# A change to a kernel

A Trainium2 kernel in raw Bass. Each change is traced through the code before it is run; then its result is given, and at the end why.

## The inputs

The reference program's inputs, by name, type and shape:

~~~text
x: float32 [8, 128, 256]
ctx_2048: float32 [8, 128, 256]
mask_BxS2_bf1: bool [8, 128]
L0_xattn_Wq: float32 [256, 256]
L0_xattn_bq: float32 [256]
L0_xattn_Wkv: float32 [256, 512]
L0_xattn_bkv: float32 [512]
L0_xattn_Wp: float32 [256, 256]
L0_xattn_bp: float32 [256]
L0_ffn_gate_w: float32 [8, 256]
L0_ffn_gate_proj_w: float32 [8, 176, 256]
L0_ffn_up_proj_w: float32 [8, 176, 256]
L0_ffn_down_proj_w: float32 [8, 256, 176]
L0_ffn_shared_gate_proj_w: float32 [704, 256]
L0_ffn_shared_up_proj_w: float32 [704, 256]
L0_ffn_shared_down_proj_w: float32 [256, 704]
L0_ffn_shared_expert_gate_w: float32 [1, 256]
L1_ffn_gate_weight: float32 [32, 256]
L1_ffn_gate_up_proj: float32 [32, 192, 256]
L1_ffn_down_proj: float32 [32, 256, 96]
L1_ffn_similarity: float32 [32, 32]
L2_xattn_ln_w: float32 [256]
L2_xattn_ln_b: float32 [256]
L2_xattn_wq: float32 [2048, 256]
L2_xattn_wq_scale: float32 []
L2_xattn_q_in_scale: float32 [256]
L2_xattn_wqx: float32 [2048, 256]
L2_xattn_wqx_scale: float32 []
L2_xattn_qx_in_scale: float32 [256]
L2_xattn_wk: float32 [1024, 256]
L2_xattn_wk_scale: float32 []
L2_xattn_k_in_scale: float32 [256]
L2_xattn_wv: float32 [1024, 256]
L2_xattn_wv_scale: float32 []
L2_xattn_v_in_scale: float32 [256]
L2_xattn_w_kv_x: float32 [2048, 256]
L2_xattn_qln_w: float32 [128]
L2_xattn_qln_b: float32 [128]
L2_xattn_kln_w: float32 [128]
L2_xattn_kln_b: float32 [128]
L2_xattn_qxln_w: float32 [128]
L2_xattn_qxln_b: float32 [128]
L2_xattn_kxln_w: float32 [128]
L2_xattn_kxln_b: float32 [128]
L2_xattn_wproj: float32 [256, 4096]
L2_xattn_proj_w_scale: float32 []
L2_xattn_proj_in_scale: float32 []
L2_xattn_proj_smooth: float32 [4096]
L2_ffn_Wg: float32 [8, 256, 256]
L2_ffn_Wu: float32 [8, 256, 256]
L2_ffn_Wd: float32 [8, 256, 256]
L2_ffn_Wr: float32 [256, 8]
L2_ffn_temperature: float32 [1]
L3_xattn_Wq: float32 [256, 256]
L3_xattn_Wk: float32 [256, 64]
L3_xattn_Wv: float32 [256, 64]
L3_xattn_Wo: float32 [256, 256]
L3_ffn_router_weight: float32 [64, 256]
L3_ffn_gate_up_proj: float32 [64, 256, 192]
L3_ffn_down_proj: float32 [64, 96, 256]
~~~

## The kernel

This version passes the check below. Parts that the changes do not touch are left out, as marked.

~~~python
from contextlib import ExitStack
import numpy as np
import concourse.bass as bass
from concourse import mybir
F32 = mybir.dt.float32
BF16 = mybir.dt.bfloat16
I16 = mybir.dt.int16
I32 = mybir.dt.int32
U8 = mybir.dt.uint8
U32 = mybir.dt.uint32
ALU = mybir.AluOpType
ACT = mybir.ActivationFunctionType
AX = mybir.AxisListType.X
P = 128
D = 256
KD = D // P
# ... lines 17 to 19 left out
HALF = 512
class Program:
# ... lines 22 to 27 left out
    def credit(self, eng, sem, n):
        cell = self.credits[:, self.n_credits:self.n_credits + 1]
        self.n_credits += 1
        if eng is self.nc.scalar:
            eng.activation(cell, self.ident[:, 0:1], ACT.Copy).then_inc(sem, n)
        else:
            eng.memset(cell, 0.0).then_inc(sem, n)
    def sb(self, name, shape, dt=F32):
        return self.ctx.enter_context(self.nc.sbuf_tensor(name, shape, dt))
# ... lines 37 to 41 left out
    v, piece, heads = pg.nc.vector, 1024, 8
    ch = Chain(None, pg.sem("l2_mean_steps"))
    def beside(dve, c):
        ch.eng = dve
        def mean(dst, rows):
            ch.link(v.tensor_reduce(dst, rows, AX, ALU.add))
            return v.tensor_scalar(dst, dst, heads / piece, None, ALU.mult)
        if c < 6 or 12 <= c < 16:
            half, (i, k) = (0, divmod(c, KD)) if c < 6 else (1, divmod(c - 10, KD))
            if half == 0:
                dve.wait_ge(pg.l2_w_in, 16 * 3)
            else:
                dve.wait_ge(pg.l2_rest_in, 16)
            rows = pg.l2_raw[:, k, i * piece:(i + 1) * piece].rearrange("p (h d) -> p h d", h=heads)
            mean(pg.l2_means[:, half, k, i * heads:(i + 1) * heads], rows).then_inc(pg.l2_mean_in, 1)
        elif c in (16, 18):
            k = (c - 16) // 2
            rows = pg.l2_wx[:, k, 0:piece].rearrange("p (h d) -> p h d", h=heads)
            dst = pg.l2_means[:, 1, k, 0:heads]
            ch.link(mean(dst, rows))
            ch.link(v.tensor_tensor(rows, rows, dst.unsqueeze(2).to_broadcast([P, heads, piece // heads]), ALU.subtract))
    return beside
def l2_split(pg, pool):
    g, piece, heads = pg.nc.gpsimd, 1024, 8
    ch, rest_in, centred = Chain(pool, pg.sem("l2_split_steps")), pg.l2_rest_in, 0
    pool.wait_ge(pg.l2_w_in, 16 * 3)
    for half, sets in enumerate((((K_, 0, 1), (Q_, 1024, 2)), ((V_, 0, 1), (QX, 1024, 2)))):
        if half:
            pool.dma_start(pg.l2_raw[:], pg.dram["l2_w"][:, :, 3072:6144]).then_inc(rest_in, 16)
            pool.wait_ge(rest_in, 16)
        for which, base, n in sets:
            for i in range(n):
                for k in range(KD):
                    at, c = base + i * piece, which * KD + k
                    raw = pg.l2_raw[:, k, at:at + piece]
                    if which == V_:
                        ch.link(g.tensor_scalar(raw, raw, pg.l2_in_scale[:, c:c + 1], None, ALU.mult))
                    else:
                        centred += 1
                        pool.wait_ge(pg.l2_mean_in, centred)
                        for h in range(heads):
                            at_h, m = at + h * P, at // P + h
                            ch.add(g.tensor_scalar(pg.l2_raw[:, k, at_h:at_h + P], pg.l2_raw[:, k, at_h:at_h + P], pg.l2_means[:, half, k, m:m + 1],
                                                   pg.l2_in_scale[:, c:c + 1], ALU.subtract, ALU.mult))
                        ch.wait()
                    for part in range(3):
                        out = pg.l2_w3[:, part, k, 3072 * half + at:3072 * half + at + piece]
                        ch.link(g.tensor_copy(out, raw))
                        if part < 2:
                            ch.link(g.tensor_tensor(raw, raw, out, ALU.subtract))
def clear_semaphores(pg):
    pg.nc.clear_and_free_semaphores(pg.sems)
    pg.sems = []
    pg.nc.all_engine_barrier()
def setup(pg):
    nc = pg.nc
    pg.x = pg.sb("x_res", [P, B, D])
    pg.xn = pg.sb("x_norm", [P, B, D])
    pg.xnT = pg.sb("x_normT", [P, KD, T])
    pg.ident = pg.sb("ident", [P, P])
    pg.identb = pg.sb("identb", [P, P], BF16)
    pg.credits, pg.n_credits = pg.sb("credits", [P, 64]), 0
    pg.zero_row = pg.sb("zero_row", [P, D])
    pg.ctxt = pg.sb("ctx_tok", [P, B, D])
    pg.ctxT = pg.sb("ctxT", [P, KD, T])
    pg.x_in, pg.ctx_in, pg.id_set = (pg.sem(n) for n in ("x_in", "ctx_in", "id_set"))
    id0 = pg.sem("id_zero")
    with ExitStack() as st:
        block = st.enter_context(nc.Block())
        @block.sync
        def _(sp):
            for half in (slice(0, B // 2), slice(B // 2, B)):
                sp.dma_start(pg.x[:, half, :], pg.dram["x"][half].rearrange("b p d -> p b d")).then_inc(pg.x_in, 16)
            sp.dma_start(pg.ctxt[:], pg.dram["ctx"].rearrange("b p d -> p b d")).then_inc(pg.ctx_in, 16)
        @block.gpsimd
        def _(pool):
            nc.gpsimd.memset(pg.ident[:], 0.0).then_inc(id0, 1)
            nc.gpsimd.memset(pg.identb[:], 0.0).then_inc(id0, 1)
            pool.wait_ge(id0, 2)
            for m in (pg.ident, pg.identb):
# ... lines 122 to 127 stand in the diff
        pg.sem(f"{name}_{n}") for n in ("stats", "meanvar", "vareps", "sd", "rstd", "negmean", "xn_act", "xn_dve", "turned", "kept"))
    PAIRS, GROUP = B // 2, B // 2
    with ExitStack() as st:
        stats = st.enter_context(nc.sbuf_tensor(f"{name}_st", [P, B, 6], F32))
        mv = st.enter_context(nc.sbuf_tensor(f"{name}_mv", [P, B, 2], F32))
        rs = st.enter_context(nc.sbuf_tensor(f"{name}_rs", [P, 3, B], F32))
        nb = st.enter_context(nc.sbuf_tensor(f"{name}_nb", [P, GROUP], F32))
        ps = [[st.enter_context(nc.psum_tensor(f"{name}_ps{i}{k}", [P, 2 * P], F32)) for k in range(KD)] for i in range(PAIRS)]
        block = st.enter_context(nc.Block())
        low, high = slice(0, GROUP), slice(GROUP, B)
        if preload is not None:
            @block.sync
            def _(sp):
                preload(sp)
        @block.vector
        def _(dve):
            v = nc.vector
            def spread(tiles):
                for t in tiles:
                    v.bn_stats(stats[:, t, :], src[:, t, :]).then_inc(stats_in, 1)
            def moments(group, tiles):
                for t in tiles:
                    dve.wait_ge(stats_in, t + 1)
                    v.bn_aggr(mv[:, t, :], stats[:, t, :]).then_inc(mean_in, 1)
                dve.wait_ge(mean_in, tiles[-1] + 1)
                if twice:
                    v.tensor_scalar(rs[:, 0, group], mv[:, group, 1], 1.0 + LN_EPS, LN_EPS ** 2, ALU.mult, ALU.add).then_inc(var_in, 1)
                else:
                    v.tensor_scalar(rs[:, 0, group], mv[:, group, 1], LN_EPS, None, ALU.add).then_inc(var_in, 1)
            if name == "l0xn":
                dve.wait_ge(pg.x_in, 16 * 2)
            spread(range(0, 4))
            moments(low, range(0, 4))
            spread(range(4, 6))
            dve.wait_ge(sd_in, 1)
            v.reciprocal(rs[:, 2, low], rs[:, 1, low]).then_inc(rs_in, 1)
            dve.wait_ge(rs_in, 1)
            v.scalar_tensor_tensor(out=nb[:], in0=mv[:, low, 0], scalar=-1.0, in1=rs[:, 2, low], op0=ALU.mult, op1=ALU.mult).then_inc(nb_in, 1)
            spread(range(6, 8))
            moments(high, range(4, 8))
            dve.wait_ge(sd_in, 2)
            v.reciprocal(rs[:, 2, high], rs[:, 1, high]).then_inc(rs_in, 1)
            dve.wait_ge(rs_in, 2)
            for t in range(GROUP, B):
                v.tensor_scalar(pg.xn[:, t, :], src[:, t, :], mv[:, t, 0:1], rs[:, 2, t:t + 1], ALU.subtract, ALU.mult).then_inc(xn_dve, 1)
            for i in range(PAIRS):
                dve.wait_ge(turned, 2 * i + 2)
                v.tensor_copy(pg.xnT[:, 1, 2 * i * P:2 * (i + 1) * P], ps[i][1][:]).then_inc(kept, 1)
        @block.scalar
        def _(act):
            s = nc.scalar
            def centre(t):
                s.activation(pg.xn[:, t, :], src[:, t, :], ACT.Identity, scale=rs[:, 2, t:t + 1], bias=nb[:, t:t + 1]).then_inc(xn_act, 1)
            act.wait_ge(var_in, 1)
            s.activation(rs[:, 1, low], rs[:, 0, low], ACT.Sqrt).then_inc(sd_in, 1)
            act.wait_ge(nb_in, 1)
            for t in range(3):
                centre(t)
            act.wait_ge(var_in, 2)
            s.activation(rs[:, 1, high], rs[:, 0, high], ACT.Sqrt).then_inc(sd_in, 1)
            centre(3)
            for i in range(PAIRS):
                act.wait_ge(turned, 2 * i + 1)
# ... lines 191 to 196 stand in the diff
                        t = 2 * i + j
                        if k == 0:
                            if t < GROUP:
                                pe.wait_ge(xn_act, t + 1)
                            else:
# ... lines 202 to 207 stand in the diff
    def __init__(self, eng, sem):
        self.eng, self.sem, self.n, self.base = eng, sem, 0, 0
    def add(self, ins):
        self.n += 1
        ins.then_inc(self.sem, 1)
    def wait(self):
        self.eng.wait_ge(self.sem, self.base + self.n)
    def link(self, ins):
        self.add(ins)
        self.wait()
def ffn_block(pg, name, E, rows, scratch, weights, n_chunks, ahead, tiles, segments, pool_last, allocate, pool_prog, act_prog, vector_prog, pe_prog,
              sp_prog=None, beside=None):
    nc = pg.nc
    moving = isinstance(tiles, int)
    SW, SH = ahead + 2, ahead + 1
    w, w_in = pg.expert_w, pg.expert_w_in
    class R:
        pass
    r = R()
    r.name, r.E, r.pg = name, E, pg
    r.w, r.w_in = pg.router_w, pg.router_w_in
    r.logits, r.steps, r.route, r.turned, r.kept, r.stored, r.consts, r.act_done, r.vec_done, r.pe_done, r.const_steps, r.const_in = (
        pg.sem(f"{name}r_{s}") for s in ("logits", "steps", "route", "turned", "kept", "stored", "consts",
                                         "act_done", "vec_done", "pe_done", "const_steps", "const_in"))
    route_in = [pg.sem(f"{name}e_route_in{j}") for j in range(2)]
    gu_done, silu_done, copied, early_done, mul_done, routed, downs, y_done, added = (
        pg.sem(f"{name}e_{n}") for n in ("gu_done", "silu_done", "copied", "early_done", "mul_done", "routed", "downs", "y_done", "added"))
    with ExitStack() as st:
        def sb(m, shape, dt=F32):
            return st.enter_context(nc.sbuf_tensor(f"{name}r_{m}", shape, dt))
        n_logits = r.w.shape[2]
        r.io = sb("iota", [P, E])
        r.ex = sb("ex", [P, B, E])
        r.cw = sb("cw", [P, B, rows])
        r.best = sb("best", [P, B, 8])
        r.at = sb("at", [P, B, 8], U32)
        r.atf = sb("atf", [P, B, 8])
        r.small = sb("small", [P, 4, B])
        h = st.enter_context(nc.sbuf_tensor(f"{name}e_h", [P, SH, T], F32))
        r.cwT = h[0:rows, ahead, :]
        sil = st.enter_context(nc.sbuf_tensor(f"{name}e_sil", [P, 2, HALF], F32))
        upc = st.enter_context(nc.sbuf_tensor(f"{name}e_up", [P, 2, HALF], F32))
        if name == "l1":
            route = pg.ctxt[:].rearrange("p (a b) d -> p a (b d)", a=2)
        else:
            route = st.enter_context(nc.sbuf_tensor(f"{name}e_route", [P, 2, T], F32))[:]
        y = st.enter_context(nc.psum_tensor(f"{name}e_y", [P, B, D], F32))
        gu = [st.enter_context(nc.psum_tensor(f"{name}e_gu{i}", [P, 2, HALF], F32)) for i in range(2)]
        def bank(i):
            return y[:, 2 * i:2 * i + 2, :].rearrange("p a d -> p (a d)")
        r.lg = bank(0).rearrange("p (b e) -> p b e", e=64)
        r.tp = r.ot = [bank(1), bank(2)]
        r.rows = [bank(3), bank(0)]
        allocate(r, sb)
        block = st.enter_context(nc.Block())
        early = 2 * ahead
        def cols(n):
            return slice((n % 2) * HALF, (n % 2 + 1) * HALF)
        def route_of(c):
            if moving:
                turn = c // 3
                return turn % 2, turn // 2
            at = 0
            for j, count in enumerate(segments):
                at += count
                if c < at:
                    return j, 0
        @block.sync
        def _(sp):
            def spread(at, n):
                return scratch[at:at + n, :].unsqueeze(1).to_broadcast([n, P // n, T])
            def turn_in(turn):
                if turn >= 2:
                    sp.wait_ge(routed, 2 * 3 * (turn - 1))
                sp.dma_start(route[:, turn % 2, :], spread(turn * tiles, tiles)).then_inc(route_in[turn % 2], 16)
            if sp_prog:
                sp_prog(r, sp)
            sp.wait_ge(r.kept, 2)
            sp.dma_start(scratch, r.cwT).then_inc(r.stored, 16)
            sp.wait_ge(r.stored, 16)
            if moving:
                turn_in(0)
                turn_in(1)
            else:
                for j, (at, n) in enumerate(tiles):
                    sp.dma_start(route[:, j, :], spread(at, n)).then_inc(route_in[j], 16)
            for c in range(SW, n_chunks):
                if moving and (c - SW + 1) % 3 == 0:
                    turn_in((c - SW + 1) // 3 + 1)
                sp.wait_ge(downs, c - SW + 1)
                sp.dma_start(w[:, c % SW, :], weights[c]).then_inc(w_in[c % SW], 16)
        @block.gpsimd
        def _(pool):
            pool_prog(r, pool)
            for n in range(early):
                pool.wait_ge(copied, n + 1)
                pool.wait_ge(silu_done, n + 1)
                nc.gpsimd.tensor_tensor(h[:, n // 2, cols(n)], sil[:, n % 2, :], upc[:, n % 2, :], ALU.mult).then_inc(early_done, 1)
            if pool_last:
                pool_last(pg, pool)
        @block.tensor
        def _(pe):
            def up(n):
                c, half = divmod(n, 2)
                pe.wait_ge(w_in[c % SW], 16 * (c // SW) + 16)
                if n >= 2 and n - 2 < early:
                    pe.wait_ge(copied, n - 1)
                    pe.wait_ge(silu_done, n - 1)
                elif n >= 2:
                    pe.wait_ge(mul_done, n - 2 - early + 1)
                for m in range(2):
                    for k in range(KD):
                        last = nc.tensor.matmul(gu[half][:, m, :], w[:, c % SW, (2 * k + m) * P:(2 * k + m + 1) * P],
                                                pg.xnT[:, k, cols(n)], start=(k == 0), stop=(k == KD - 1))
                last.then_inc(gu_done, 1)
            def down(c):
                pe.wait_ge(routed, 2 * c + 2)
                for t in range(B):
                    last = nc.tensor.matmul(y[:, t, :], h[:, c % SH, t * P:(t + 1) * P], w[:, c % SW, WG:CHUNK],
                                            start=(c == 0 and t % 2 == 0), stop=False, skip_group_check=True)
                    if c == n_chunks - 1 and t % 2:
                        last.then_inc(y_done, 1)
                if c < n_chunks - 1:
                    last.then_inc(downs, 1)
            filled = [0]
            def fill(n):
                for _ in range(n):
                    up(filled[0])
                    filled[0] += 1
            r.fill_pe = fill
            pe.wait_ge(r.w_in, 16)
            for t in range(B):
                for k in range(KD):
                    last = nc.tensor.matmul(r.lg[:, t, 0:n_logits], pg.xnT[:, k, t * P:(t + 1) * P], r.w[:, k, :],
                                            start=(k == 0), stop=(k == KD - 1))
            last.then_inc(r.logits, 1)
            pe_prog(r, pe)
            pe.wait_ge(r.route, 1)
            for g in range(2):
                for i in range(4):
                    last = nc.tensor.transpose(r.tp[g][0:rows, i * P:(i + 1) * P], r.cw[:, 4 * g + i, :], pg.ident[:])
                last.then_inc(r.turned, 1)
            fill(early - filled[0])
            pe.wait_ge(r.kept, 2)
            for c in range(n_chunks):
                if c + ahead < n_chunks:
# ... lines 354 to 359 stand in the diff
            filled = [0]
            def silu(n):
                act.wait_ge(gu_done, n + 1)
                if 2 <= n < early + 2:
                    act.wait_ge(early_done, n - 1)
                if n < early:
                    s.activation(upc[:, n % 2, :], gu[n % 2][:, 1, :], ACT.Copy).then_inc(copied, 1)
                s.activation(sil[:, n % 2, :], gu[n % 2][:, 0, :], ACT.Silu).then_inc(silu_done, 1)
            def fill(n):
                for _ in range(n):
                    silu(filled[0])
                    filled[0] += 1
            r.fill_act = fill
            act_prog(r, act)
            for g in range(2):
                act.wait_ge(r.turned, g + 1)
                s.activation(r.cwT[:, g * HALF:(g + 1) * HALF], r.tp[g][0:rows, :], ACT.Copy).then_inc(r.kept, 1)
            for n in range(filled[0], 2 * n_chunks):
                silu(n)
        @block.vector
        def _(dve):
            v = nc.vector
            vector_prog(r, dve, Chain(dve, r.steps))
            def multiply(n):
                c = n // 2
                dve.wait_ge(silu_done, n + 1)
                if n % 2 == 0 and c >= SH:
                    dve.wait_ge(downs, c - SH + 1)
                v.tensor_tensor(h[:, c % SH, cols(n)], sil[:, n % 2, :], gu[n % 2][:, 1, :], ALU.mult).then_inc(mul_done, 1)
            def weigh(c):
                buf, use = route_of(c)
                dve.wait_ge(route_in[buf], 16 * use + 16)
                for n in (2 * c, 2 * c + 1):
                    if n < early:
                        dve.wait_ge(early_done, n + 1)
                    else:
                        dve.wait_ge(mul_done, n - early + 1)
                    v.tensor_tensor(h[:, c % SH, cols(n)], h[:, c % SH, cols(n)], route[:, buf, cols(n)], ALU.mult).then_inc(routed, 1)
            for c in range(n_chunks):
                weigh(c)
                if c + ahead < n_chunks:
                    multiply(2 * (c + ahead))
                    multiply(2 * (c + ahead) + 1)
                if beside:
                    beside(dve, c)
            for b in range(4):
                dve.wait_ge(y_done, b + 1)
                v.tensor_tensor(pg.x[:, 2 * b:2 * b + 2, :], pg.x[:, 2 * b:2 * b + 2, :], y[:, 2 * b:2 * b + 2, :], ALU.add).then_inc(added, 1)
            dve.wait_ge(added, 4)
def soft_vector(r, dve, ch):
    v, E = r.pg.nc.vector, r.E
    wide = [P, B, E]
    ch.link(v.tensor_reduce(r.small[:, 0, :], r.lg[:, :, 0:E], AX, ALU.max))
    v.tensor_tensor(r.ex[:], r.lg[:, :, 0:E], r.small[:, 0, :].unsqueeze(2).to_broadcast(wide), ALU.subtract).then_inc(r.vec_done, 1)
    dve.wait_ge(r.act_done, 2)
    ch.link(v.tensor_reduce(r.small[:, 1, :], r.ex[:], AX, ALU.add))
    ch.link(v.reciprocal(r.small[:, 2, :], r.small[:, 1, :]))
    ch.link(v.tensor_tensor(r.ex[:], r.ex[:], r.small[:, 2, :].unsqueeze(2).to_broadcast(wide), ALU.mult))
def best_vector(r, ch, src):
    v = r.pg.nc.vector
    for t in range(B):
        ch.add(v.max(r.best[:, t, :], src[:, t, :]))
    ch.wait()
    for t in range(B):
        ch.add(v.max_index(r.at[:, t, :], r.best[:, t, :], src[:, t, :]))
    ch.wait()
    ch.link(v.tensor_copy(r.atf[:], r.at[:]))
def two_best(r, dve, ch, src, one):
    v = r.pg.nc.vector
    wide = [P, B, r.E]
    best_vector(r, ch, src)
    dve.wait_ge(r.consts, 1)
    for j in range(2):
        ch.add(v.tensor_tensor(one[:, j], r.io[:].unsqueeze(1).to_broadcast(wide), r.atf[:, :, j:j + 1].to_broadcast(wide), ALU.is_equal))
    ch.wait()
    ch.link(v.tensor_tensor(one[:, 0], one[:, 0], one[:, 1], ALU.add))
def iota_pool(r, pool):
    r.pg.nc.gpsimd.iota(r.io[:], [[1, r.E]], 0, 0, allow_small_or_imprecise_dtypes=True).then_inc(r.consts, 1)
def exp_scalar(r, act):
    act.wait_ge(r.vec_done, 1)
# ... lines 440 to 458 left out
def router_l1(pg, scratch, *args):
# ... lines 460 to 481 left out
    def pe_prog(r, pe):
        r.fill_pe(2)
        pe.wait_ge(r.vec_done, 2)
        for g in range(2):
            for i in range(4):
                last = nc.tensor.transpose(r.ot[g][:, i * P:(i + 1) * P],
                                           r.one[:, 4 * g + i, S:K, :].rearrange("p k e -> p (k e)"), pg.ident[:])
# ... lines 489 to 614 left out
def attention_l1(pg):
# ... lines 616 to 621 left out
    with ExitStack() as st:
        def sb(m, shape, dt=F32):
            return st.enter_context(nc.sbuf_tensor(f"l1x_{m}", shape, dt))
        def psum(m, shape, dt=F32):
            return st.enter_context(nc.psum_tensor(f"l1x_{m}", shape, dt))
# ... lines 627 to 637 left out
        on = sb("on", [P, 2, D])
# ... lines 639 to 689 left out
        def _(pe):
            def score(q, pr):
                b, par = divmod(q, 2)
                ps = freed(pe, "s", q, pr)
# ... lines 694 to 696 left out
                for mh in range(2):
                    for jj in range(2):
                        rows = slice(32 * (2 * pr + jj), 32 * (2 * pr + jj) + 32)
                        last = nc.tensor.matmul(ps[:, jj, mh * D:(mh + 1) * D], qm[rows, par, b, mh * P:(mh + 1) * P], cb[rows, par, b, :],
                                                start=True, stop=True)
                last.then_inc(scores, 1)
            def turn_max(q):
# ... lines 704 to 706 left out
                for mh in range(2):
                    last = nc.tensor.transpose(nmT[:, mh * P:(mh + 1) * P], nm[:, q % 2, mh, :], pg.ident[:])
                last.then_inc(nm_turned, 1)
            def shift(q, pr):
                b, par = divmod(q, 2)
                ps = freed(pe, "t", q, pr)
                if pr == 0:
                    pe.wait_ge(augmented, q + 1)
                for nh in range(2):
                    for jj in range(2):
                        rows = slice(32 * (2 * pr + jj), 32 * (2 * pr + jj) + 32)
                        last = nc.tensor.matmul(ps[:, jj, nh * D:(nh + 1) * D], cb[rows, par, b, nh * P:(nh + 1) * P], qa[rows, par, :],
# ... lines 719 to 748 left out
        def _(act):
# ... lines 750 to 754 left out
            for q in range(Q):
                for pr in range(2):
# ... lines 757 to 759 left out
                    ps = ring[slot_of["t", q, pr] % 3]
                    nc.scalar.activation(pT[:, q % 2, 2 * pr:2 * pr + 2].rearrange("p j k n -> p (j k n)"),
                                         ps[:].rearrange("p j n -> p (j n)"), ACT.Exp).then_inc(exped, 1)
        @block.vector
        def _(dve):
# ... lines 765 to 771 left out
            def top(q, pr):
                par = q % 2
                z = C * (1 - par)
                ps = ring[slot_of["s", q, pr] % 3]
                out = nm[:, par].rearrange("p m (j r) -> p j m r", r=32)[:, 2 * pr:2 * pr + 2, :, z]
                dve.wait_ge(scores, 2 * q + pr + 1)
                v.tensor_reduce(out, ps[:].rearrange("p j (m n) -> p j m n", m=2), AX, ALU.max, negate=True).then_inc(maxed, 1)
# ... lines 779 to 806 left out
def attention_l3(pg, pre):
# ... lines 808 to 814 left out
    with ExitStack() as st:
        def sb(m, shape, dt=F32):
            return st.enter_context(nc.sbuf_tensor(f"l3x_{m}", shape, dt))
        def psum(m, shape, dt=F32):
            return st.enter_context(nc.psum_tensor(f"l3x_{m}", shape, dt))
# ... lines 820 to 837 left out
        on = sb("on", [P, 2, D])
# ... lines 839 to 874 left out
        def _(pe):
# ... lines 876 to 890 left out
            def score(b, pr):
                ps = freed(pe, "s", b, pr)
                if b == 0 and pr == 0:
                    pe.wait_ge(s["proj_kept"], kept_after[-1])
                for j in range(J):
                    for jj in range(2):
                        g = 2 * pr + jj
                        last = nc.tensor.matmul(ps[:, jj, tile(j)], qT[rows(g), j, tile(b)], kT[rows(g), tile(b)], start=True, stop=True)
                last.then_inc(s["scores"], 1)
            def turn_max(b):
# ... lines 901 to 903 left out
                for j in range(J):
                    last = nc.tensor.transpose(nmT[:, tile(j)], nm[:, b % 2, j, :], pg.ident[:])
                last.then_inc(s["nm_turned"], 1)
            def shift(b, pr):
                ps = freed(pe, "t", b, pr)
                pe.wait_ge(s["augmented"], b + 1)
                for jj in range(2):
                    g = 2 * pr + jj
                    last = nc.tensor.matmul(ps[:, jj, :], kT[rows(g), tile(b)], qa[rows(g), b % 2].rearrange("p j q -> p (j q)"), start=True, stop=True)
# ... lines 913 to 920 left out
            def turn_back(b):
# ... lines 922 to 924 left out
                for j in range(J):
                    last = nc.tensor.transpose(bk[:, tile(j)], oS[:, b % 2, tile(j)], pg.ident[:])
                last.then_inc(s["o_back"], 1)
            def turn_output(b):
# ... lines 929 to 931 left out
                for k in range(KD):
                    last = nc.tensor.transpose(f[:, tile(k)], on[:, b % 2, tile(k)], pg.ident[:])
# ... lines 934 to 987 left out
        def _(dve):
            vec, ch = nc.vector, Chain(dve, s["steps"])
            ch.link(vec.tensor_reduce(sel[:], pg.ident[:].rearrange("p (g r) -> p r g", r=32), AX, ALU.add))
# ... lines 991 to 999 left out
            def keep(n):
                what, half, j = jobs[n]
                dve.wait_ge(s["proj"], n + 1)
                if what == "q":
                    ps = banks[n % 8].rearrange("p (b q) -> p b q", q=P)
                    vec.scalar_tensor_tensor(out=qT[:, j, half * HALF:(half + 1) * HALF].rearrange("p (b q) -> p b q", q=P), in0=ps, scalar=0.25,
# ... lines 1006 to 1061 left out
def attention_l2(pg, pre):
# ... lines 1063 to 1067 left out
    with outer:
        def ob(m, shape, dt=F32):
            return outer.enter_context(nc.sbuf_tensor(f"l2x_{m}", shape, dt))
# ... lines 1071 to 1079 left out
        with ExitStack() as st:
            def sb(m, shape, dt=F32):
                return st.enter_context(nc.sbuf_tensor(f"l2q_{m}", shape, dt))
# ... lines 1083 to 1159 left out
        with ExitStack() as st:
            def sb(m, shape, dt=F32):
                return st.enter_context(nc.sbuf_tensor(f"l2x_{m}", shape, dt))
            def psum(m, shape, dt=F32):
                return st.enter_context(nc.psum_tensor(f"l2x_{m}", shape, dt))
# ... lines 1165 to 1274 left out
            def _(pe):
                def fn(pi, ai, zi, wi):
                    for t in range(8):
# ... lines 1278 to 1295 left out
                        if job := norm_due(t, 6, pi, ai):
# ... lines 1297 to 1299 left out
                            for j in range(U):
                                last = nc.tensor.transpose(tr[:, j, :], raw[:, u, j, :], pg.ident[:])
                            last.then_inc(s["ln_turned"], 1)
                        if job := due(t, 6, ai, zi, wi):
# ... lines 1304 to 1306 left out
                            for j in range(U):
                                last = nc.tensor.transpose(pt[:, j, :], p[:, a % 2, j, :], pg.ident[:])
# ... lines 1309 to 1443 left out
        for tile, (_, _, source) in zip(self.tiles, self.items):
# ... lines 1445 to 1453 left out
def attention_l0(pg, pre):
# ... lines 1455 to 1458 left out
    with outer:
        def ob(m, shape, dt=F32):
            return outer.enter_context(nc.sbuf_tensor(f"l0x_{m}", shape, dt))
# ... lines 1462 to 1468 left out
        names = ("ctx_turned", "ctx_kept", "proj", "kept", "steps", "v_in", "v_turned", "v_kept", "q_ready", "k_ready", "turned", "aug_kept", "v_ready", "v_zeroed", "aug_zeroed", "x_biased", "q_ints")
        s = {m: pg.sem(f"l0p_{m}") for m in names}
        with ExitStack() as st:
            def sb(m, shape, dt=F32):
                return st.enter_context(nc.sbuf_tensor(f"l0p_{m}", shape, dt))
# ... lines 1474 to 1481 left out
            ps = [st.enter_context(nc.psum_tensor(f"l0p_ps{i}", [P, 512], F32)) for i in range(8)]
# ... lines 1483 to 1496 left out
            def _(pe):
                pe.wait_ge(pre.arrived, 16 * 5)
                def turn_context():
                    pe.wait_ge(pg.ctx_in, 16)
                    for g in range(2):
                        for k in range(KD):
                            for i in range(4):
                                last = nc.tensor.transpose(ps[4 + 2 * g + k][:, i * P:(i + 1) * P], pg.ctxt[:, 4 * g + i, k * P:(k + 1) * P], pg.ident[:])
                            last.then_inc(s["ctx_turned"], 1)
                for n, (src, w) in enumerate(((pg.xnT, wq[:]), (pg.ctxT, wkv[:, :, 0:D]))):
# ... lines 1507 to 1509 left out
                    for i in range(4):
                        for t in (2 * i, 2 * i + 1):
                            for k in range(KD):
                                last = nc.tensor.matmul(ps[4 * n + i][:, (t % 2) * D:(t % 2 + 1) * D], src[:, k, t * P:(t + 1) * P], w[:, k, :],
                                                        start=(k == 0), stop=(k == KD - 1))
                        last.then_inc(s["proj"], 1)
                def project_values():
                    for c in range(KD):
                        for g in range(2):
                            pe.wait_ge(s["kept"], 4 + 2 * c + g + 1)
                            for k in range(KD):
                                last = nc.tensor.matmul(ps[4 + 2 * c + g][:], wkv[:, k, D + c * P:D + (c + 1) * P], pg.ctxT[:, k, g * HALF:(g + 1) * HALF],
                                                        start=(k == 0), stop=(k == KD - 1))
                            last.then_inc(s["proj"], 1)
                for n in range(2):
                    pe.wait_ge(s["aug_zeroed"], n + 1)
                    for h in range(H):
# ... lines 1527 to 1533 left out
                        out = ps[m % 4][:].bitcast(BF16)
# ... lines 1535 to 1541 left out
                for c in range(KD):
                    out = ps[4 + c][:].bitcast(BF16)
# ... lines 1544 to 1547 left out
            def _(act):
                for g in range(2):
                    for k in range(KD):
                        act.wait_ge(s["ctx_turned"], 2 * g + k + 1)
                        nc.scalar.activation(pg.ctxT[:, k, g * HALF:(g + 1) * HALF], ps[4 + 2 * g + k][:], ACT.Copy).then_inc(s["ctx_kept"], 1)
                act.wait_ge(pre.arrived, 16 * 5)
                for m in range(2 * H):
                    act.wait_ge(s["turned"], m + 1)
                    dst, width = ((qT, T), (kT, HALF))[m // H]
                    nc.scalar.activation(dst[:, m % H, :], ps[m % 4][:].bitcast(BF16)[:, 0:width], ACT.Copy).then_inc(s["aug_kept"], 1)
                    if VALUES_AT <= m < VALUES_AT + 4:
                        c, g = divmod(m - VALUES_AT, 2)
                        act.wait_ge(s["proj"], 8 + 2 * c + g + 1)
                        nc.scalar.activation(vT[:, c, g * HALF:(g + 1) * HALF], ps[4 + 2 * c + g][:], ACT.Identity, bias=bv[:, c:c + 1], scale=1.0)\
                            .then_inc(s["v_in"], 1)
            @block.vector
            def _(dve):
# ... lines 1565 to 1569 left out
                for n in range(2):
                    a = qk[:, n].rearrange("p b d -> p (b d)").rearrange("p (n c) -> p n c", c=C)
                    by_tile = a.rearrange("p (h b) c -> p b h c", b=B)
                    for i in range(4):
                        dve.wait_ge(s["proj"], 4 * n + i + 1)
                        vec.tensor_tensor(by_tile[:, 2 * i:2 * i + 2], ps[4 * n + i][:].rearrange("p (t h c) -> p t h c", t=2, c=C),
                                          bias[:, n:n + 1, :].to_broadcast([P, 2, D]).rearrange("p t (h c) -> p t h c", c=C), ALU.add).then_inc(s["kept"], 1)
                    dve.wait_ge(s["kept"], 4 * n + 4)
# ... lines 1578 to 1608 left out
                for c in range(KD):
                    dve.wait_ge(s["v_turned"], c + 1)
                    vec.tensor_copy(v[:, :, 8 * c:8 * c + 8, 0:C], ps[4 + c][:].bitcast(BF16).rearrange("p (t h c) -> p t h c", t=B, c=C))\
# ... lines 1612 to 1615 left out
        N, GROUP, LAG = B * H, 4, 6
        with ExitStack() as st:
            def sb(m, shape, dt=F32):
                return st.enter_context(nc.sbuf_tensor(f"l0m_{m}", shape, dt))
            def psum(m, shape, dt=F32):
                return st.enter_context(nc.psum_tensor(f"l0m_{m}", shape, dt))
# ... lines 1622 to 1629 left out
            on = sb("on", [P, 2, D])
# ... lines 1631 to 1655 left out
            def _(pe):
# ... lines 1657 to 1676 left out
                def turn_back(b):
# ... lines 1678 to 1680 left out
                    for g in range(H // GROUP):
                        last = nc.tensor.transpose(f_ps[:, g * P:(g + 1) * P], oS[:, b % 2, g * P:(g + 1) * P], pg.ident[:])
                    last.then_inc(s["o_back"], 1)
                def turn_output(b):
                    pe.wait_ge(s["scaled"], b + 1)
                    for k in range(KD):
                        last = nc.tensor.transpose(f_ps[:, k * P:(k + 1) * P], on[:, b % 2, k * P:(k + 1) * P], pg.ident[:])
# ... lines 1688 to 1759 left out
def moe_l3(pg, pre, xw, rows):
    nc, E, K, CAP, F = pg.nc, 64, 8, 128, 96
    GROUP, LOADS, AHEAD, FIRST, NY = 4, 6, 16, 8, 4
# ... lines 1763 to 1773 left out
    with ExitStack() as st:
        def sb(m, shape, dt=F32):
            return st.enter_context(nc.sbuf_tensor(f"l3m_{m}", shape, dt))
# ... lines 1777 to 1787 left out
        before = sb("before", [P, P], BF16)
# ... lines 1789 to 1809 left out
        ps = [st.enter_context(nc.psum_tensor(f"l3m_ps{i}", [P, HALF], F32)) for i in range(8)]
        x_ps, gu_ps, h_ps, y_ps = ps[0:2], ps[2:4], ps[4:6], ps[6:8]
# ... lines 1812 to 1864 left out
        def _(pe):
# ... lines 1866 to 1877 left out
            for g in range(2):
                for i in range(4):
                    last = nc.tensor.transpose(key_ps[g][:, i * P:(i + 1) * P], key[:, 4 * g + i, :], pg.ident[:])
                last.then_inc(s["turned"], 1)
            pe.wait_ge(s["listed"], 1)
            for g in range(2):
                rows = slice(64 * g, 64 * g + 64)
                last = nc.tensor.matmul(list_ps[rows, 0:E], lst[rows, :], pg.ident[rows, rows], start=True, stop=True)
            last.then_inc(s["list_turned"], 1)
            def turn_x(e):
# ... lines 1888 to 1890 left out
                for k in range(KD):
                    last = nc.tensor.transpose(x_ps[e % 2][:, k * P:(k + 1) * P], xg[:, e % AHEAD, k * P:(k + 1) * P], pg.ident[:])
# ... lines 1893 to 1903 left out
            def turn_h(e):
# ... lines 1905 to 1907 left out
                nc.tensor.transpose(h_ps[e % 2][0:F, 0:P], h[:, e % 2, :], pg.ident[:]).then_inc(s["h_turned"], 1)
# ... lines 1909 to 2023 left out
        pg = Program(nc, ctx, dram, out)
# ... lines 2025 to 2027 left out
        pg.l2_kv = nc.dram_tensor("l2_kv", (4 * B, P, 512), F32, kind="Internal").ap()
        pg.l3_rows = nc.dram_tensor("l3_rows", (8 * T + 4 * P, D), F32, kind="Internal").ap()
        pg.rows_zeroed = nc.alloc_semaphore(name="l3_rows_zeroed")
# ... lines 2031 to 2086 left out
def ffn_chunks(gate, up, down, group, per):
    E, F, _ = gate.shape
# ... lines 2089 to 2092 left out
    gu = np.stack([g, u], 1).reshape(-1, 2, 128, 2, 128)
    gu = gu.transpose(0, 4, 3, 1, 2).reshape(-1, 128, 512)
    return np.concatenate([gu, d], 2)
def layout(v):
# ... lines 2097 to 2133 left out
    gu = v["L3_ffn_gate_up_proj"].reshape(64, 2, 128, 192).transpose(0, 2, 1, 3).reshape(64, 128, 384)
    down = np.concatenate([v["L3_ffn_down_proj"], np.zeros((64, 32, 256), np.float32)], 1)
    a["l3_moe"] = np.concatenate([gu, down], 2).reshape(16, 4, 128, 640).transpose(0, 2, 1, 3).reshape(16, 128, 2560)
# ... lines 2137 to 2150 left out
~~~

## The check

Each version is built for the chip and then run in the instruction-level simulator with its race detector on. The run must end, and the outputs must be finite and agree with the reference within bounds. A version can fail by a data race, a semaphore race, a deadlock, NaN or inf, wrong values, a read of memory that it has not written, or a refusal by the build. The simulator fills memory that was never written with NaN and refuses most reads of bytes that still belong to an earlier tile. The race detector takes semaphore waits and drains, with what follows from them, as order. Queue order serves between TensorE's matmuls and transposes, except in the row-tile case below; on another engine it does not order a compute instruction's write after an earlier compute instruction's read, whatever the distance. It also counts as data races, when nothing orders them, two engines on one PSUM bank and 32-partition quadrant, reads included; two matmuls from different row tiles of one tiling mode into one bank and quadrant; and two Pool instructions in which different Q7 cores both read or both write the same 16 partitions, the cores being counted from each operand's start partition. A wait on an engine's compute instruction covers its earlier compute instructions. Most reads of SBUF or PSUM bytes last written under another tensor's name are refused, padding included.

## Change 1, to the kernel above

~~~diff
--- before.py
+++ after.py
@@ -122,6 +122,9 @@
                 nc.gpsimd.affine_select(out=m[:], in_=m[:], compare_op=ALU.not_equal, fill=1.0, base=0,
                                         pattern=[[-1, P]], channel_multiplier=1).then_inc(pg.id_set, 1)
             nc.gpsimd.memset(pg.zero_row[:], 0.0).then_inc(id0, 1)
+def keep_busy(pg, unread, n):
+    for _ in range(n):
+        pg.nc.tensor.matmul(unread, pg.ident[:], pg.ident[:], start=True, stop=True)
 def norm(pg, name, src, preload=None, twice=False):
     nc = pg.nc
     stats_in, mean_in, var_in, sd_in, rs_in, nb_in, xn_act, xn_dve, turned, kept = (
@@ -191,6 +194,7 @@
                 s.activation(pg.xnT[:, 0, 2 * i * P:2 * (i + 1) * P], ps[i][0][:], ACT.Copy).then_inc(kept, 1)
         @block.tensor
         def _(pe):
+            keep_busy(pg, ps[0][0][:, 0:P], 8)
             for i in range(PAIRS):
                 for k in range(KD):
                     for j in range(2):
@@ -202,6 +206,8 @@
                                 pe.wait_ge(xn_dve, t - GROUP + 1)
                         last = nc.tensor.transpose(ps[i][k][:, j * P:(j + 1) * P], pg.xn[:, t, k * P:(k + 1) * P], pg.ident[:])
                     last.then_inc(turned, 1)
+                if i + 1 < PAIRS:
+                    keep_busy(pg, ps[i + 1][0][:, 0:P], 2)
 WG = 4 * P
 CHUNK = WG + D
 class Chain:
@@ -354,6 +360,7 @@
                     up(2 * (c + ahead))
                     up(2 * (c + ahead) + 1)
                 down(c)
+            keep_busy(pg, gu[0][:, 0, 0:P], 8)
         @block.scalar
         def _(act):
             s = nc.scalar
~~~

### Trace

1. The hunks.
 - `keep_busy(pg, unread, n)`: n matmuls of `pg.ident` by `pg.ident` into a given PSUM slice, `start=True, stop=True`, with no increment and no wait.
 - norm, head of the PE program: 8 of them into `ps[0][0][:, 0:P]`.
 - norm, after each pair but the last: 2 into `ps[i + 1][0][:, 0:P]`.
 - ffn_block, end of the PE program: 8 into `gu[0][:, 0, 0:P]`.
 - No semaphore, shape or tag changes.

2. Legality. Both operands are fp32 SBUF [128,128]; the output is fp32 PSUM [128,128], 512 B per partition, inside one bank. Contraction 128 and N=128 are legal. Each matmul opens and closes its own group. `pg.ident` is the operand name that the transposes already use.

3. Norm's banks. `ps[i][k]` is [P,256] fp32, eight tensors. Could `ps[i][0]` and `ps[i][1]` share a 2 KiB bank? ACT copies `ps[i][0]` once `turned >= 2*i + 1`, while PE may be transposing into `ps[i][1]`. Sharing would make the starting version collide, so each tensor has its own bank.

4. In-loop trips.
 - i=0: transposes bring `turned` to 1 and 2, then two matmuls go to `ps[1][0]`. ACT may be reading `ps[0][0]` and DVE `ps[0][1]`: other banks.
 - i=1: the target is `ps[2][0]`, whose first reader waits for `turned >= 5`. PE reaches 5 only after the real transposes of i=2, k=0.
 - i=2: the target is `ps[3][0]`, read at 7. i=3 adds none.
 - The transposes for j=0 and j=1 then rewrite columns 0:128 and 128:256. TensorE matmuls complete in program order, as the Trainium skill's TensorE page states, and these are full-array operations rather than row tiles. Junk therefore never survives, and no count of `turned` moves.

5. Do the flags harm a sum? A start clears written-bits over the bank, as the Trainium skill's PSUM page says. In norm no accumulation is open there. Only transposes follow, and their columns are disjoint.

6. Head of norm: is `pg.ident` written before PE reads it with no wait? Pool writes it by `affine_select` with `.then_inc(pg.id_set, 1)` in setup's Block. The old first PE instruction waited for `xn_act >= 1`. That chain runs ACT, `nb_in`, DVE, `stats_in` and `pg.x_in`; no Pool instruction stands in it. The old transpose read `pg.ident` on exactly that basis. So Pool's writes were ordered before norm's PE program outside the chain: by the end of setup's Block, or by something in left-out lines ahead of norm. An end-of-Block order holds for the first instruction too. A left-out wait on ACT or DVE alone would not cover it; no printed line shows one.

7. Later norms: the 8 matmuls overwrite a bank that the previous block's ACT or DVE may have read last. Formerly `xn_act` also covered those reads. After ffn_block, DVE closes with `dve.wait_ge(added, 4)`, so its reads of `y` are complete before its Block ends; the last ACT reads of `gu` are covered in step 8. After the attention blocks the closing lines are left out. The order across Block ends inferred in step 6 from Pool to PE covers these engines as well.

8. End of ffn_block. `gu[0][:, 0, :]` is a full bank, last read by ACT in `silu(2*n_chunks - 2)`. Is that read finished? `down(n_chunks - 1)` waits for `routed >= 2*n_chunks`. DVE's `weigh` there waits for `mul_done >= 2*n_chunks - early`, and `multiply(n)` waits for `silu_done >= n + 1`. The last silu is therefore complete. DVE's multiply reads `gu[0][:, 1, :]`, another bank, and is complete too.

9. DVE's final additions read `y`, four banks, while the junk enters `gu`, the other four: no collision. `y`'s accumulation bits are untouched. Do the unsignalled matmuls leak into the next block? In a following norm, PE writes first, and every reader waits on a later PE increment, which covers earlier ones. Elsewhere the Block's end must serve. `pg.ident` is not rewritten in any printed line.

10. Weighing. No new wait means no new deadlock. Junk lands only in slices rewritten before they are read, or never read. The riskiest access is the unguarded first read of `pg.ident`; what closes it is that the old transposes had no printed Pool dependency either, so the order comes from before norm. The forecast is a pass, with the residual risk a race at a block boundary.

Verdict before the run: it passes the check (chance of passing: 84 in 100).

### Result

The version passed the check.

## Why change 1 passed

A near version failed with a semaphore race:

~~~text
SemaphoreRace: PE (I-198) waits for semaphore $115 l0xn_kept >= 2, which can be met by Activation (I-150) (incremented it to 1), DVE (I-131) (incremented it to 2) and also by Activation (I-150) (incremented it to 1), Activation (I-152) (incremented it to 3): on hardware the wait may pass after either.
~~~

From that version to this one:

~~~diff
--- before.py
+++ after.py
@@ -207,7 +207,6 @@
                         last = nc.tensor.transpose(ps[i][k][:, j * P:(j + 1) * P], pg.xn[:, t, k * P:(k + 1) * P], pg.ident[:])
                     last.then_inc(turned, 1)
-                if i == PAIRS - 1:
-                    pe.wait_ge(kept, KD)
-                keep_busy(pg, ps[(i + 1) % PAIRS][0][:, 0:P], 2)
+                if i + 1 < PAIRS:
+                    keep_busy(pg, ps[i + 1][0][:, 0:P], 2)
 WG = 4 * P
 CHUNK = WG + D
~~~

The easiest place to break is the added pair of matmuls inside norm's loop: they write a PSUM bank that ACT copies out. The line that keeps this right is `if i + 1 < PAIRS:`. With PAIRS = 4 the targets are only `ps[1][0]`, `ps[2][0]` and `ps[3][0]`. ACT first reads them at `turned` >= 3, 5 and 7, increments that PE makes after the junk and after the real transposes, which overwrite columns 0:128. The junk therefore needs no wait and is never read.

The near version wrapped round with `ps[(i + 1) % PAIRS][0]`. On the last trip it hit `ps[0][0]`, which ACT copies in that same norm, so it added `pe.wait_ge(kept, KD)`, that is `kept >= 2`. Both ACT's and DVE's copies increment `kept`. The message shows 2 reached by Activation I-150 with DVE I-131, or by Activation I-150 and I-152. The rule behind the message is that an increment which the wait did not count, and which could stand in for one that it counted, must be ordered after the wait or after the increments that it counted; Activation I-152 is ordered neither after that wait nor after DVE I-131. This version drops both the wrap and the wait.

The other additions rest on printed or earlier order: in ffn_block, `routed`, `mul_done` and `silu_done` put the last `silu` read of `gu[0][:, 0, :]` before the final eight matmuls.

On a chip. No chip run of this version is shown, and a pass in the simulator leaves that open.

The trace in hindsight. The forecast was right. Step 4 decided it, listing the targets `ps[1][0]`, `ps[2][0]`, `ps[3][0]`, the last two against `turned` 5 and 7, and noting that "i=3 adds none", the trip on which the near version failed. Step 8 closed the other bank by counts that recompute.

Step 10 named the unguarded first read of `pg.ident` as riskiest. Its closure in step 6, and step 7's order after the attention blocks, were inferred, not read from printed lines. The clean run settles both for the checker: `pg.ident` is ordered before the first matmul, and no earlier reader of the norm's first bank is left unordered. The trace did not consider a wait on `kept`; this version has none in the loop.

To carry over. When filler matmuls are added between real ones, list each trip's target bank and check that its next reader waits on a later TensorE increment; if a target was already handed to a reader, check that any wait added for it counts that reader's increment or a later one that covers it, and that every increment it does not count, and which could stand in for one that it counts, is ordered after the wait or after the increments that it counts.
